# A change to a kernel

A Trainium2 kernel in raw Bass. Each change is traced through the code before it is run; then its result is given, and at the end why.

## The inputs

The reference program's inputs, by name, type and shape:

~~~text
x: float32 [3125, 128]
src: int32 [50000]
dst: int32 [50000]
edge_attr_32: float32 [50000, 32]
L0_gnn_W1: float32 [512, 128]
L0_gnn_b1: float32 [512]
L0_gnn_W2: float32 [128, 512]
L0_gnn_b2: float32 [128]
L1_gnn_epsilon: float32 [1]
L1_gnn_We: float32 [32, 128]
L1_gnn_be: float32 [128]
L1_gnn_W1: float32 [128, 128]
L1_gnn_b1: float32 [128]
L1_gnn_g1: float32 [128]
L1_gnn_beta1: float32 [128]
L1_gnn_W2: float32 [128, 128]
L1_gnn_b2: float32 [128]
L1_gnn_g2: float32 [128]
L1_gnn_beta2: float32 [128]
L2_gnn_W1: float32 [128, 128]
L2_gnn_b1: float32 [128]
L2_gnn_W2: float32 [128, 128]
L2_gnn_b2: float32 [128]
L3_gnn_Mw: float32 [3, 128, 256]
L3_gnn_Mb: float32 [3, 128]
L3_gnn_Uw: float32 [3, 128, 1664]
L3_gnn_Ub: float32 [3, 128]
L3_gnn_bn_g: float32 [3, 128]
L3_gnn_bn_b: float32 [3, 128]
L3_gnn_mix_w: float32 [3, 128, 128]
L3_gnn_mix_b: float32 [3, 128]
L3_gnn_ln_g: float32 [3, 128]
L3_gnn_ln_b: float32 [3, 128]
~~~

## The kernel

This version passes the check below. Parts that the changes do not touch are left out, as marked.

~~~python
from contextlib import ExitStack
import numpy as np
import concourse.bass as bass
from concourse import mybir
F32 = mybir.dt.float32
BF16 = mybir.dt.bfloat16
F16 = mybir.dt.float16
I32 = mybir.dt.int32
ALU = mybir.AluOpType
ACT = mybir.ActivationFunctionType
AX = mybir.AxisListType
RMAX = bass.bass_isa.ReduceOp.max
ds = bass.ds
P = 128
N = 3125
E = 50000
D = 128
NB = -(-N // P)
NP = NB * P
# ... lines 20 to 22 left out
WD = 64
NW = NP // WD
KEYS = NB * WD
LAYERS = 3
GB = 5
NG = NB // GB
# ... lines 29 to 32 left out
CB = 512
NCB = -(-NP // CB)
# ... lines 35 to 44 left out
assert EG - 2 == 3 * sum(ETURNS) and -(-E // P) <= TC * P
EP0 = 3 * EC
V_X3, V_LAYER = 18, 5
S_X3, S_LAYER = 6, 2
MM3 = 5 * NB + 7
CALLS = 5
T = -(-E // P)
EP = P * T
Q = 4
# ... lines 54 to 59 stand in the diff
    return SLABS_LAYER[slot] * layer + CALLS * SLABS[slot]
def gathered_before(layer, slot):
    return layer * sum(16 * len(cols_of(g)) for g in range(slot, GT, RING))
def written_before(layer, slot):
    return 16 * (1 + layer * len(range(slot, GT, RING)))
SLABS = [9, 8, 8]
SLABS_LAYER = [13, 12]
TURNS = (GT - RING) // (2 * RING)
FIRST = RING + 2 * RING * TURNS
assert NB == 2 * TURNS + 3 and FIRST < GT
WEIGHTS = {
    "L0_W1T": [P, HID], "L0_b1": [P, HC], "L0_W2T": [P, HC, D],
    "L1_W1": [P, D], "L1_W2": [P, D], "L1_cols": [P, 7],
    "L2_W1": [P, D], "L2_W2": [P, D],
    "rows": [P, 3, D],
# ... lines 75 to 80 left out
def gnn_kernel(nc, ins, out):
# ... lines 82 to 87 left out
    with ExitStack() as ctx:
# ... lines 89 to 92 left out
        psum = ctx.enter_context(nc.psum_tensor("psum", [P, 8 * 512], F32))
        identity = sb("identity", [P, P], F32)
# ... lines 95 to 106 left out
        weights = {name: sb("w_" + name, shape, F32) for name, shape in WEIGHTS.items()}
# ... lines 108 to 110 left out
        rdeg = sb("rdeg", [P, NB], F32)
# ... lines 112 to 118 left out
        stats = sb("stats", [P, NB, 6], F32)
        mv = sb("mv", [P, NB, 2], F32)
        rstd = sb("rstd", [P, NB], F32)
        std = sb("std", [P, NB], F32)
# ... lines 123 to 129 left out
        eps = sb("eps", [P, 2], F32)
# ... lines 131 to 175 left out
        sums = sbb("sums", [P, NW], F32)
# ... lines 177 to 193 left out
        hs = sb("hs", [P, NB, 6, D], BF16)
        slab = [sb(f"slab{i}", [P, NB * P], BF16) for i in range(3)]
        slab_rest = sb("slab_rest", [P, NB * P], BF16)
        agg = sb("agg", [P, NB, D], F32)
        g = sb("g", [P, NB, D], F32)
        ft = sb("ft", [P, NP], F32)
        ft2 = sb("ft2", [P, NP], F32)
        turned = sb("turned", [P, 2, 4 * D], F32)
# ... lines 202 to 275 left out
        s_ln_stats = sem("s_ln_stats")
        s_ln_std = sem("s_ln_std")
        s_ln_rstd = sem("s_ln_rstd")
        s_ln_x = sem("s_ln_x")
        s_ln_hi = sem("s_ln_hi")
        s_ln_rest = sem("s_ln_rest")
        s_ln_mid = sem("s_ln_mid")
        s_ln_lo = sem("s_ln_lo")
# ... lines 284 to 287 left out
        s_hi = sem("s_hi")
        s_r1 = sem("s_r1")
        s_mid = sem("s_mid")
        s_hs = sem("s_hs")
# ... lines 292 to 296 left out
        s_tr = sem("s_tr")
        s_trc = sem("s_trc")
        s_mm = sem("s_mm")
        s_res = sem("s_res")
        s_xt = sem("s_xt")
# ... lines 302 to 314 left out
        s_rows = sem("s_rows")
        s_group = sem("s_group")
        s_std = sem("s_std")
# ... lines 318 to 323 left out
        s_grp = sem("s_grp")
# ... lines 325 to 343 left out
        s_fin = sem("s_fin")
# ... lines 345 to 362 left out
        def bank(i):
            return psum[:, i * 512:(i + 1) * 512]
        def in_turn(eng, n, body, first=None):
            if first:
                first()
                for s in range(1, n):
                    body(s, s, 0)
            with eng.Fori(1 if first else 0, NB // n) as i:
                for s in range(n):
# ... lines 372 to 377 stand in the diff
                for s in range(3):
                    if past:
                        normal(i - 1, s)
                    if opening and isinstance(i, int) and i == 0 and s == 0:
                        opening()
                    elif body is not None:
                        body(3 * i + s, s, i)
                    if edges:
                        group(3 * i + (first + s), s, i + before, EC)
# ... lines 387 to 411 left out
        def _(sp):
# ... lines 413 to 417 left out
            for name in ONCE:
                sp.dma_start(weights[name][:], ins["in_" + name]).then_inc(s_w, 16)
            def layer_weights(names, l, sem):
                for name in names:
                    v = ins["in_" + name][ds(l, 1)]
                    v = v.rearrange("l p a b -> (l p) a b") if len(v.shape) == 4 else v.rearrange("l p a -> (l p) a")
                    sp.dma_start(weights[name][:], v).then_inc(sem, 16)
# ... lines 425 to 428 left out
            def counts(c, n):
                sp.wait_ge(s_spmm, NB * c + 3)
                sp.sem_inc(s_past, 1)
                flag = sp.value_load(overflow[0:1, 0:1], min_val=0, max_val=1)
# ... lines 433 to 508 left out
        def _(pool):
# ... lines 510 to 544 left out
            nc.gpsimd.affine_select(out=minus_one[:], in_=zeros[:, 0:P], compare_op=ALU.not_equal, fill=-1.0,
                                    base=0, pattern=[[-1, P]], channel_multiplier=1).then_inc(s_const, 1)
# ... lines 547 to 604 left out
        def _(dve):
            made = [0]
            def step(ins_):
                made[0] += 1
                ins_.then_inc(s_dve, 1)
                dve.wait_ge(s_dve, made[0])
# ... lines 611 to 657 left out
            for c in range(TC):
                last = V.tensor_scalar(pick[:, c, :], tile_at[:], lane[:, 0:1], float(c * P), ALU.subtract,
# ... lines 660 to 667 left out
            for k in range(2):
                ins_ = V.tensor_scalar(row_below[:, k * KEYS:(k + 1) * KEYS], key_row[:], last_now[:, k:k + 1], None,
# ... lines 670 to 703 left out
            def blk(tile, b):
                return tile[:, b, :] if len(tile.shape) == 3 else tile[:, b * P:(b + 1) * P]
            def flat(tile):
                return tile[:].rearrange("p b f -> p (b f)")
            groups_done = [0]
            def by_groups(op):
                for b in range(NB):
                    ins_ = op(b)
                    if b % GB == GB - 1:
                        ins_.then_inc(s_group, 1)
                groups_done[0] += NG
                dve.wait_ge(s_group, groups_done[0])
                dve.sem_inc(s_rows, 1)
            def split(n, source, at):
                for i in range(NG):
                    group = slice(GB * i, GB * i + GB)
                    dve.wait_ge(s_hi, NG * n + (i + 1))
                    V.tensor_tensor(agg[:, group, :], source[:, group, :], hs[:, group, at, :],
                                    ALU.subtract).then_inc(s_r1, 1)
                for i in range(NG):
                    group = slice(GB * i, GB * i + GB)
                    dve.wait_ge(s_mid, NG * n + (i + 1))
                    V.tensor_tensor(hs[:, group, at + 2, :], agg[:, group, :], hs[:, group, at + 1, :],
                                    ALU.subtract).then_inc(s_hs, 1)
                dve.wait_ge(s_hs, NG * n + NG)
# ... lines 729 to 741 left out
            def normal_rows(i, part, n=3):
                now = slice(3 * i, 3 * i + n)
                if part == 3:
                    dve.wait_ge(s_fin, 4 * (3 * i + n) + finished[0])
                    for k in range(n):
                        last = V.bn_aggr(row(mv, 3 * i + k), row(stats, 3 * i + k))
                    last.then_inc(s_ln_stats, 1)
                elif part == 0:
                    dve.wait_ge(s_ln_std, i + 1)
                    V.reciprocal(rstd[:, now], std[:, now]).then_inc(s_ln_rstd, 1)
                    dve.wait_ge(s_ln_rstd, i + 1)
                    for k in range(n):
                        last = V.tensor_scalar(row(x, 3 * i + k), row(agg, 3 * i + k), row(mv, 3 * i + k)[:, 0:1],
                                               rstd[:, ds(3 * i + k, 1)], ALU.subtract, ALU.mult)
                    last.then_inc(s_ln_x, 1)
                elif part == 1:
                    dve.wait_ge(s_ln_hi, i + 1)
                    V.tensor_tensor(agg[:, now, :], x[:, now, :], hs[:, now, 3, :], ALU.subtract).then_inc(s_ln_rest, 1)
                else:
                    dve.wait_ge(s_ln_mid, i + 1)
                    V.tensor_tensor(hs[:, now, 5, :], agg[:, now, :], hs[:, now, 4, :], ALU.subtract).then_inc(s_ln_lo, 1)
            def carry_edges():
# ... lines 764 to 770 stand in the diff
                                    AX.X, ALU.add).then_inc(s_agg, 1)
                    dve.wait_ge(s_agg, NB * c + b + 4)
                    for j, next_step in enumerate(finish):
                        if j:
                            dve.wait_ge(s_fin, len(finish) * b + (finished[0] + j))
                        next_step(b, row(agg, b)).then_inc(s_fin, 1)
                if c == 0:
                    beside_edges(dve, c, take, edge_chain)
                elif c == 1:
                    beside_edges(dve, c, take, edge_chain, normal_rows, True)
                    carry_edges()
                    normal_rows(NB // 3, 3, 1)
                    for s in range(3):
# ... lines 784 to 790 stand in the diff
                return lambda b, rows: V.tensor_tensor(rows, rows, row(tile, b), ALU.add)
            def times(col):
                return lambda b, rows: V.tensor_scalar(rows, rows, col[:, ds(b, 1)], None, ALU.mult)
            def layer_norm(source, stds):
                if source is not None:
                    for b in range(NB):
                        last = V.bn_stats(stats[:, b, :], source[:, b, :])
                    step(last)
                for b in range(NB):
                    last = V.bn_aggr(mv[:, b, :], stats[:, b, :])
                last.then_inc(s_rows, 1)
                dve.wait_ge(s_std, stds)
                step(V.reciprocal(rstd[:], std[:]))
            def normalized(target, source):
                return lambda b: V.tensor_scalar(target[:, b, :], source[:, b, :], mv[:, b, 0:1], rstd[:, b:b + 1],
                                                 ALU.subtract, ALU.mult)
            def chunk_stats(source, i):
                return V.bn_stats(cstats[:, i, :], source[:, i * CB:min(N, (i + 1) * CB)])
            def batch_norm(gamma, beta, stds):
                V.bn_aggr(cmv[:], cstats[:].rearrange("p a b -> p (a b)")).then_inc(s_rows, 1)
                dve.wait_ge(s_std, stds)
# ... lines 812 to 814 left out
                V.tensor_tensor(cshift[:], beta, cshift[:], ALU.subtract).then_inc(s_rows, 1)
            def results(base, n, take):
                for b in range(n):
                    dve.wait_ge(s_mm, base + (b + 1))
                    take(b, bank(4 + b % 2)).then_inc(s_res, 1)
            step(V.tensor_scalar(d_self[:], deg[:], 1.0, None, ALU.add))
            V.tensor_scalar(some[:], deg[:], 0.5, None, ALU.is_ge).then_inc(s_rows, 1)
            cols, rows3 = weights["L1_cols"], weights["rows"]
# ... lines 823 to 834 left out
            dve.wait_ge(s_std, 1)
# ... lines 836 to 846 left out
            by_groups(lambda b: V.tensor_scalar(g[:, b, :], x[:, b, :], dinv[:, b:b + 1], None, ALU.mult))
            split(0, g, 0)
            gather_sums(0, plus(g), times(dinv),
                        lambda b, rows: V.tensor_scalar(ft2[:, ds(b * P, P)], iota_p[:], pk[:, ds(b, 1)], None,
                                                        ALU.is_equal))
            dve.sem_inc(s_sel, 1)
            dve.sem_inc(s_rows, 1)
            results(0, NB, lambda b, ps: V.tensor_scalar(g[:, b, :], ps[:, 0:D], dinv[:, b:b + 1], None, ALU.mult))
            dve.wait_ge(s_res, NB)
            dve.sem_inc(s_rows, 1)
            split(1, g, 0)
            gather_sums(1, plus(g),
                        lambda b, rows: V.scalar_tensor_tensor(rows, rows, dinv[:, ds(b, 1)], rows3[:, 0, :],
                                                               ALU.mult, ALU.add),
                        lambda b, rows: V.scalar_tensor_tensor(rows, rows, 0.0, row(x, b), ALU.max, ALU.add),
# ... lines 862 to 878 stand in the diff
                dve.wait_ge(s_mm, 2 * NB + i + 1)
                V.tensor_scalar(ft2[:, c], bank(4 + i % 2)[:, 0:c.stop - c.start], cols[:, 3:4], None,
                                ALU.add).then_inc(s_res, 1)
                dve.wait_ge(s_res, 2 * NB + i + 1)
                last = chunk_stats(ft2, i)
            step(last)
            batch_norm(cols[:, 4:5], cols[:, 5:6], 4)
            for b in range(NB):
                dve.wait_ge(s_mm, 2 * NB + NCB + b + 1)
                V.tensor_tensor(agg[:, b, :], bank(4 + b % 2)[:, 0:D], x[:, b, :], ALU.add).then_inc(s_res, 1)
                dve.wait_ge(s_res, 2 * NB + NCB + b + 1)
                last = V.bn_stats(stats[:, b, :], agg[:, b, :])
            step(last)
# ... lines 892 to 919 stand in the diff
                at = 2048 + 1024 * (i % 2)
                V.tensor_copy(flat(g)[:, GB * D * i:GB * D * (i + 1)], psum[:, at:at + GB * D]).then_inc(s_g, 1)
            def first_indices(l):
                if l:
                    dve.wait_ge(s_run, 2 * T * l)
                for k in range(RING):
                    V.tensor_copy(idx_now[:, k, :], src_pt[:, Q * k:Q * k + Q]).then_inc(s_idx, 1)
            def told_by(ins_):
                made[0] += 1
                ins_.then_inc(s_dve, 1)
# ... lines 930 to 933 left out
            for l in range(LAYERS):
                def told(k):
                    return V_LAYER * l + V_X3 + k
                def take_indices(first, k):
                    n = len(cols_of(k)) if isinstance(first, int) and first == 0 else Q
                    V.tensor_copy(idx_now[:, k % RING, 0:n], src_pt[:, ds(Q * first + Q * k, n)]).then_inc(s_idx, 1)
                dve.wait_ge(s_g, NG * l + NG)
                V.tensor_copy(cstats[:, 0, 0:1], dinv[:, 0:1]).then_inc(s_rows, 1)
                V.tensor_tensor(ft[:], flat(g), flat(g), ALU.mult).then_inc(s_rows, 1)
                dve.wait_ge(s_rows, told(2))
# ... lines 944 to 947 left out
                def both_sums(b, odd):
                    n = NB * l + b
                    dve.wait_ge(s_spmm, n + (NB * 5 + 4))
                    for k in range(2):
                        last = V.tensor_reduce(var_tmp[:, k, :], bank(2 + 2 * odd + k)[:, 0:3 * D].rearrange(
                            "p (s f) -> p f s", s=3), AX.X, ALU.add)
                    last.then_inc(s_agg, 1)
                def variances(b):
# ... lines 956 to 958 left out
                    V.tensor_tensor(var_tmp[:, 1, :], var_tmp[:, 1, :], ft[:, ds(b * D, D)], ALU.add).then_inc(s_var, 1)
# ... lines 960 to 965 left out
                    V.tensor_tensor(var_tmp[:, 3, :], var_tmp[:, 1, :], var_tmp[:, 2, :], ALU.subtract).then_inc(
# ... lines 967 to 970 left out
                def take_part(b):
                    n = NB * l + b
                    u0 = ft2[:, ds(b * D, D)]
                    ps = bank(7)
# ... lines 975 to 985 left out
                def columns(turn, k):
# ... lines 987 to 994 left out
                    for j in range(n):
                        at, rows = run[:, slot, j, :], rows_g[:, slot, j, :]
# ... lines 997 to 1034 left out
                for e, (first_op, then_op) in enumerate(((ALU.add, ALU.max), (ALU.add, ALU.min))):
                    last = V.tensor_tensor_scan(carry_t[:, e, 1:P + 1], mask_turn[:, e, :], bank(0)[:, e * P:(e + 1) * P],
# ... lines 1037 to 1040 left out
                def merge(i, part):
# ... lines 1042 to 1048 left out
                    else:
                        ins_ = V.tensor_tensor(ends[:, at, part - 2, :], ends[:, at, part - 2, :],
# ... lines 1051 to 1054 left out
                for i in range(PAIRS):
                    at = slice(2 * i, min(NB, 2 * i + 2))
                    ps = bank(2 + i % 4).rearrange("p (b s f) -> p b s f", b=2, s=2)[:, 0:at.stop - at.start]
# ... lines 1058 to 1063 left out
                for b in range(NB):
# ... lines 1065 to 1069 left out
                    ps = bank(2 + b % 2)
# ... lines 1071 to 1076 left out
                    if b >= 3 and (b - 3) % (CB // P) == CB // P - 1:
                        dve.wait_ge(s_act, NB * l + (b - 2))
                        last = chunk_stats(flat(edge_sum), (b - 3) // (CB // P))
                dve.wait_ge(s_act, NB * l + NB)
                for i in range((NB - 3) // (CB // P), NCB):
                    last = chunk_stats(flat(edge_sum), i)
# ... lines 1083 to 1111 left out
                for b in range(NB):
                    last = V.bn_aggr(mv[:, b, :], stats[:, b, :])
# ... lines 1114 to 1144 left out
        def _(act):
            A = nc.scalar
# ... lines 1147 to 1159 left out
            with act.Fori(0, NB) as b:
                for h in range(2):
# ... lines 1162 to 1174 left out
                    if h == 0:
                        act.wait_ge(s_prime, 1)
                        act.wait_ge(s_count, b + 1)
                        rows = row_dst[:, ds(b, 1), :].rearrange("p a t -> p (a t)")
                        for k in range(2):
                            last = A.activation(below[:, k, :], rows, ACT.Relu, bias=node[:, k, ds(b, 1)], scale=-1.0,
# ... lines 1181 to 1186 left out
            def split(n, source, at, groups=None, between=None):
                for i in range(NG):
                    group = slice(GB * i, GB * i + GB)
                    if groups is not None:
                        act.wait_ge(s_group, groups + (i + 1))
                    A.copy(hs[:, group, at, :], source[:, group, :]).then_inc(s_hi, 1)
                    if between:
                        between()
                for i in range(NG):
                    group = slice(GB * i, GB * i + GB)
                    act.wait_ge(s_r1, NG * n + (i + 1))
                    A.copy(hs[:, group, at + 1, :], agg[:, group, :]).then_inc(s_mid, 1)
                    if between:
                        between()
            def turned_blocks(trs, trcs, mms, width):
                for b in range(NB):
                    act.wait_ge(s_tr, trs + (b + 1))
                    if b >= 2:
                        act.wait_ge(s_mm, mms + (b - 1))
                    A.copy(turned[:, b % 2, 0:width], bank(b % 2)[:, 0:width]).then_inc(s_trc, 1)
# ... lines 1207 to 1221 left out
            def root_of(rows, target, source, e):
                act.wait_ge(s_rows, rows)
                A.activation(target, source, ACT.Sqrt, bias=eps[:, e:e + 1]).then_inc(s_std, 1)
            act.wait_ge(s_flag, 2)
            act.dma_start(scan_dram[EP:EP + 1, :], far_row[:]).then_inc(s_far, 16)
            act.wait_ge(s_rows, 1)
            A.activation(log4[:], d_self[:], ACT.Ln, bias=ones[:, 0:1])
            A.activation(root[:], d_self[:], ACT.Sqrt).then_inc(s_std, 1)
            split(0, g, 0, groups=0)
            beside_edges(act, 0, None, edge_features)
            cols = weights["L1_cols"]
            for i in range(NB + 1):
                if i < NB:
                    act.wait_ge(s_tr, i + 1)
                    if i >= 2:
                        act.wait_ge(s_hid, i - 1)
                    A.copy(turned[:, i % 2, 0:D], bank(i % 2)[:, 0:D]).then_inc(s_trc, 1)
                if i >= 1:
                    b = i - 1
                    act.wait_ge(s_hid, b + 1)
                    if b >= 2:
                        act.wait_ge(s_mm, b - 1)
                    for k in range(HC):
                        last = A.activation(hidden[:, b % 2, k, :], bank(2 + b % 2)[:, k * P:(k + 1) * P], ACT.Relu,
                                            bias=weights["L0_b1"][:, k:k + 1])
                    last.then_inc(s_hidr, 1)
            act.wait_ge(s_rows, 4)
            sel_groups = [0]
            def copy_sel():
                i = sel_groups[0]
                if i < NG:
                    act.wait_ge(s_sel_turned, i + 1)
                    at = 1024 * (i % 2)
                    A.copy(ft[:, GB * P * i:GB * P * (i + 1)], psum[:, at:at + GB * P]).then_inc(s_sel_copy, 1)
                sel_groups[0] += 1
            def normal_rows(i, part, n=3):
                now = ds(3 * i, n)
                if part == 0:
                    act.wait_ge(s_ln_stats, i + 1)
                    A.activation(std[:, now], mv[:, now, 1:2].rearrange("p b s -> p (b s)"), ACT.Sqrt,
                                 bias=eps[:, 0:1]).then_inc(s_ln_std, 1)
                    act.wait_ge(s_ln_x, i + 1)
                    A.copy(hs[:, now, 3, :], x[:, now, :]).then_inc(s_ln_hi, 1)
                elif part == 1:
                    act.wait_ge(s_ln_rest, i + 1)
                    A.copy(hs[:, now, 4, :], agg[:, now, :]).then_inc(s_ln_mid, 1)
            split(1, g, 0, between=copy_sel)
            beside_edges(act, 1, None, edge_features, normal_rows)
            act.wait_ge(s_eback, 1)
            A.copy(ecarry[:], bank(7)[:, 0:P]).then_inc(s_ecarry, 1)
            for part in range(2):
                normal_rows(NB // 3, part, 1)
            act.sem_inc(s_std, 1)
            def sel_block(b, slot, turn):
# ... lines 1276 to 1284 stand in the diff
                c = slice(i * 512, min(NP, (i + 1) * 512))
                A.activation(ft[:, c], ft[:, c], ACT.Relu, bias=cshift[:, 0:1], scale=cscale[:, 0:1]).then_inc(s_z, 1)
            root_of(10, cstd[:], cmv[:, 1:2], 0)
            act.wait_ge(s_rows, 11)
            for b in range(NB):
                if b >= 2:
                    act.wait_ge(s_mm, 2 * NB + 7 + b - 1)
                A.activation(turned[:, b % 2, 0:D], ft2[:, b * P:(b + 1) * P], ACT.Relu, bias=cshift[:, 0:1],
# ... lines 1293 to 1302 stand in the diff
                A.copy(ft2[:, GB * P * i:GB * P * (i + 1)], psum[:, at:at + GB * P]).then_inc(s_xc, 1)
            for i in range(NG):
                copy_xt(0, i)
            for l in range(LAYERS):
                def told(k):
                    return V_LAYER * l + V_X3 + k
                mms = NB * l + MM3
                taken, turns = [0], [0]
                def take_bu():
                    turns[0] += 1
                    while taken[0] < NB and taken[0] * 4 * NG < turns[0] * NB:
                        b = taken[0]
                        act.wait_ge(s_bu, NB * l + (b + 1))
                        A.copy(edge_sum[:, b, :], bank(6 + b % 2)[:, 0:D])
                        A.copy(ft2[:, b * P:(b + 1) * P], bank(6 + b % 2)[:, D:2 * D]).then_inc(s_ab, 1)
                        taken[0] += 1
                act.wait_ge(s_rows, told(1))
                split(2 * l + 4, g, 0, between=take_bu)
                act.wait_ge(s_rows, told(2))
                split(2 * l + 5, ft[:].rearrange("p (b f) -> p b f", b=NB), 3, between=take_bu)
                assert taken[0] == NB
                def deviations(b):
# ... lines 1325 to 1327 left out
                    A.activation(std_now[:], var_now[:], ACT.Sqrt, bias=eps[:, 1:2]).then_inc(s_std_now, 1)
                def var_turned(b):
# ... lines 1330 to 1334 left out
                    A.copy(vturned[:], bank(6)[:, 0:2 * D]).then_inc(s_vturned, 1)
# ... lines 1336 to 1339 left out
                A.copy(carry[:], bank(1)[:, 0:2 * D]).then_inc(s_carry, 1)
                deviations(NB - 1)
                var_turned(NB - 1)
                for i in range(NB + 2):
                    if i < NB:
                        act.wait_ge(s_tr, NB * l + (4 * NB + i + 1))
                        if i >= 2:
                            act.wait_ge(s_mm, mms + (i - 1))
                        A.copy(turned[:, i % 2, 0:2 * D], bank(i % 2)[:, 0:2 * D]).then_inc(s_trc, 1)
                    if i >= 2:
                        b = i - 2
                        act.wait_ge(s_ut, NB * l + (b + 3))
                        A.mul(edge_sum[:, b, :], bank(4 + b % 2)[:, 0:D], float(np.sqrt(np.float32(1.0 / N)))).then_inc(
# ... lines 1353 to 1362 left out
                def normalize(i):
                    for b in range(GB * i, GB * i + GB):
                        last = A.activation(agg[:, b, :], agg[:, b, :], ACT.Identity, bias=minus_mean[:, b:b + 1],
# ... lines 1366 to 1381 left out
        def _(pe):
# ... lines 1383 to 1426 left out
            def without_first_part(b, h):
                pe.wait_ge(s_prime, 1)
                pe.wait_ge(s_part0, 2 * b + h)
                rows = part_now[0][:].rearrange("p (k h d) -> p k h d", h=2, d=WD)[:, :, 1 - h, :]
# ... lines 1431 to 1434 left out
            def window(b, h, lo, hi, first):
# ... lines 1436 to 1442 left out
                T_.matmul(psum[:, 2048 * h:2048 * h + 1], zeros[:, 0:P], zeros[:, 0:1], start=False, stop=True,
                          skip_group_check=True).then_inc(s_win, 1)
# ... lines 1445 to 1451 left out
                lo = hi
            pe.wait_ge(s_part1, NW + 1)
            pe.wait_ge(s_cum, 1)
            T_.matmul(bank(0)[:, 0:NB], shift[:], cum[:, 1:NB + 1], start=True, stop=False)
            T_.matmul(bank(0)[:, 0:NB], corner[:], cum[:, 0:NB], start=False, stop=True).then_inc(s_before, 1)
            without_first_part(NB, 0)
            def sums(c, n):
                flag = pe.value_load(overflow[0:1, 0:1], min_val=0, max_val=1)
# ... lines 1460 to 1474 stand in the diff
                                 skip_group_check=True)
                with pe.If(flag > 0):
                    pe.wait_ge(s_prime, 1)
                    pe.wait_ge(s_slab_rest, 16 * (NB * c + b) + 16)
                    for k in range(NB):
                        for ps, at in zip(banks, ats):
                            mm = T_.matmul(ps[:, 0:3 * D], slab_rest[:, k * P:(k + 1) * P],
                                          hs[:, k, at:at + 3, :].rearrange("p s f -> p (s f)"), start=False,
                                          stop=False, skip_group_check=True)
                    mm.then_inc(s_rest_used, 1)
                if c == 2:
                    pe.wait_ge(s_prime, 1)
                    pe.wait_ge(s_sel_now, b + 1)
                    T_.matmul(banks[0][:, 0:D], hidden[:, 0, slot, :], ecarry[:], start=False, stop=False,
                              skip_group_check=True)
                k = NB - 1
                for ps, at in zip(banks, ats):
                    mm = T_.matmul(ps[:, 0:3 * D], counts[:, k * P:(k + 1) * P],
                                  hs[:, k, at:at + 3, :].rearrange("p s f -> p (s f)"), start=False, stop=True,
                                  skip_group_check=True)
                mm.then_inc(s_spmm, 1)
# ... lines 1496 to 1503 left out
            def turn(b, source, trcs):
                if b >= 2:
                    pe.wait_ge(s_trc, trcs + (b - 1))
                T_.transpose(bank(b % 2)[:, 0:P], source[:, b, :], identity[:]).then_inc(s_tr, 1)
            def turned_products(source, trcs, ress, product):
                for i in range(NB + 1):
                    if i < NB and source is not None:
                        turn(i, source, trcs)
                    if i >= 1:
                        b = i - 1
                        pe.wait_ge(s_trc, trcs + (b + 1))
# ... lines 1515 to 1522 stand in the diff
            pe.wait_ge(s_we3, 16)
            one, first = sums(0, 0)
            beside_edges(pe, 0, one, edge_products, opening=first)
            pe.wait_ge(s_rows, 3)
            for i in range(NB + 2):
                if i < NB:
                    turn(i, agg, 0)
                if 1 <= i <= NB:
                    b = i - 1
                    pe.wait_ge(s_trc, b + 1)
                    if b >= 2:
                        pe.wait_ge(s_hidr, b - 1)
                    for k in range(HC):
                        mm = T_.matmul(bank(2 + b % 2)[:, k * P:(k + 1) * P], weights["L0_W1T"][:, k * P:(k + 1) * P],
                                      turned[:, b % 2, 0:P], start=True, stop=True, skip_group_check=True)
                    mm.then_inc(s_hid, 1)
                if i >= 2:
                    b = i - 2
                    pe.wait_ge(s_hidr, b + 1)
                    if b >= 2:
                        pe.wait_ge(s_res, b - 1)
# ... lines 1544 to 1546 left out
                    mm.then_inc(s_mm, 1)
            pe.wait_ge(s_sel, 1)
            for i in range(NG):
                if i >= 2:
                    pe.wait_ge(s_sel_copy, i - 1)
                for j in range(GB):
                    at, b = 1024 * (i % 2) + j * P, GB * i + j
                    mm = T_.transpose(psum[:, at:at + P], ft2[:, b * P:(b + 1) * P], identity[:])
                mm.then_inc(s_sel_turned, 1)
            pe.wait_ge(s_sel_copy, NG)
            one, first = sums(1, 1)
            beside_edges(pe, 1, one, edge_products, opening=first)
            pe.wait_ge(s_ef, ET + NT)
            pe.wait_ge(s_erun, EP0 + T)
            T_.transpose(bank(6)[:, 0:P], esum[:, (EG - 1) % 3, EL - 1, :], identity[:]).then_inc(s_etr, 1)
            pe.wait_ge(s_ecarry_t, 1)
            T_.transpose(bank(7)[:, 0:P], ecarry_t[:, 0:P], identity[:]).then_inc(s_eback, 1)
# ... lines 1564 to 1573 stand in the diff
                if i >= 2:
                    pe.wait_ge(s_res, 2 * NB + i - 1)
                T_.matmul(bank(4 + i % 2)[:, 0:c.stop - c.start], weights["L1_W2"][:], ft[:, c], start=True,
# ... lines 1577 to 1596 stand in the diff
                        at = 1024 * (i % 2) + j * P
                        mm = T_.transpose(psum[:, at:at + P], x[:, GB * i + j, :], identity[:])
                    mm.then_inc(s_xt, 1)
                def source_part(k):
                    pe.wait_ge(s_xc, NG * l + (k + 1))
                    if k >= 2:
                        pe.wait_ge(s_g, NG * l + (k - 1))
                    for j in range(GB):
                        at, b = 2048 + 1024 * (k % 2) + j * D, GB * k + j
                        mm = T_.matmul(psum[:, at:at + D], ft2[:, b * P:(b + 1) * P], weights["M"][:, 0:D],
                                      start=True, stop=True, skip_group_check=True)
# ... lines 1608 to 1621 left out
                pe.wait_ge(s_hs, 10 * l + 30)
                flag = pe.value_load(overflow[0:1, 0:1], min_val=0, max_val=1)
                def turn_var(b):
# ... lines 1625 to 1628 left out
                    T_.transpose(bank(6)[:, P:2 * P], var_now[:], identity[:]).then_inc(s_vtr, 1)
# ... lines 1630 to 1698 left out
                def add_shift(j):
                    n = min(NB, 4 * j + 4) - 4 * j
                    T_.matmul(bank(j)[:, 0:n * D].rearrange("p (b f) -> p b f", f=D), ones16,
                             row_three.unsqueeze(1).to_broadcast([P, n, D]), start=False, stop=True,
                             skip_group_check=True).then_inc(s_mixed, 1)
# ... lines 1704 to 1781 left out
~~~

## The check

Each version is built for the chip and then run in the instruction-level simulator with its race detector on. The run must end, and the outputs must be finite and agree with the reference within bounds. A version can fail by a data race, a semaphore race, a deadlock, NaN or inf, wrong values, a read of memory that it has not written, or a refusal by the build. The simulator fills memory that was never written with NaN and refuses most reads of bytes that still belong to an earlier tile.

## Change 1, to the kernel above

~~~diff
--- before.py
+++ after.py
@@ -54,6 +54,7 @@
 GT = -(-T // Q)
 RING = 4
 PAIRS = -(-NB // 2)
+FINISHED = {2: 7 * NB, 3: 9 * NB, 4: 11 * NB}
 def cols_of(g):
     return range(Q * g, min(T, Q * g + Q))
 def loads_before(layer, slot):
@@ -372,6 +373,8 @@
                     body(n * i + s, s, i)
             for s in range(NB % n):
                 body(NB // n * n + s, s, NB // n)
+        def turned_at(b):
+            return turned[:, b % 3 // 2, b % 3 % 2 * P:b % 3 % 2 * P + P]
         def beside_edges(eng, c, body, group, normal=None, unroll=False, opening=None):
             first, before = (3 * sum(ETURNS[0:c]), sum(ETURNS[0:c]))
             def turn(i, edges, past):
@@ -764,7 +767,7 @@
                 dve.wait_ge(s_etr, 1)
                 V.tensor_tensor_scan(ecarry_t[:, 1:P + 1], same_turn[:], bank(6)[:, 0:P], ecarry_t[:, 0:1], ALU.mult,
                                      ALU.add).then_inc(s_ecarry_t, 1)
-            def gather_sums(c, *finish):
+            def gather_sums(c, *finish, behind=None, late=0):
                 def take(b, slot, turn):
                     dve.wait_ge(s_spmm, NB * c + b + 4)
                     V.tensor_reduce(row(agg, b), bank(slot)[:, 0:3 * D].rearrange("p (s f) -> p f s", s=3),
@@ -784,7 +787,10 @@
                         normal_rows(NB // 3, s, 1)
                     dve.wait_ge(s_ln_lo, NB // 3 + 1)
                 else:
-                    in_turn(dve, 3, take)
+                    for b in range(NB + late):
+                        if b < NB:
+                            take(b, b % 3, b // 3)
+                        behind(b)
                 finished[0] += len(finish) * NB
                 dve.wait_ge(s_fin, finished[0])
             def plus(tile):
@@ -862,17 +868,23 @@
                         lambda b, rows: V.bn_stats(row(stats, b), rows))
             dve.sem_inc(s_rows, 2)
             dve.wait_ge(s_eends, 16 * NB)
+            def result_of(base, r, take):
+                dve.wait_ge(s_mm, base + (r + 1))
+                take(r, bank(3 + r % 3)[:, P:2 * P]).then_inc(s_res, 1)
+                dve.wait_ge(s_res, base + (r + 1))
+            def first_hidden(b):
+                r = b - 3
+                if r >= 0:
+                    result_of(NB, r, lambda r, ps: V.tensor_scalar(blk(ft, r), ps, cols[:, 0:1], None, ALU.add))
+                    if r % (CB // P) == CB // P - 1 or r == NB - 1:
+                        ins_ = chunk_stats(ft, r // (CB // P))
+                        if r == NB - 1:
+                            step(ins_)
             gather_sums(2, plus(edge_sum),
                         lambda b, rows: V.scalar_tensor_tensor(rows, row(x, b), one_eps[:, 0:1], rows,
-                                                               ALU.mult, ALU.add))
+                                                               ALU.mult, ALU.add),
+                        behind=first_hidden, late=3)
             dve.sem_inc(s_rows, 1)
-            for i in range(NCB):
-                for b in range(i * CB // P, min(NB, (i + 1) * CB // P)):
-                    dve.wait_ge(s_mm, NB + (b + 1))
-                    V.tensor_scalar(blk(ft, b), bank(4 + b % 2)[:, 0:D], cols[:, 0:1], None, ALU.add).then_inc(s_res, 1)
-                dve.wait_ge(s_res, NB + (b + 1))
-                last = chunk_stats(ft, i)
-            step(last)
             batch_norm(cols[:, 1:2], cols[:, 2:3], 3)
             for i in range(NCB):
                 c = slice(i * CB, min(NP, (i + 1) * CB))
@@ -892,28 +904,42 @@
             layer_norm(None, 5)
             by_groups(normalized(x, agg))
             split(2, x, 0)
-            gather_sums(3, plus(x), times(rdeg))
-            dve.sem_inc(s_rows, 1)
-            results(3 * NB + 7, NB, lambda b, ps: V.tensor_tensor(g[:, b, :], ps[:, 0:D], rows3[:, 1, :], ALU.add))
-            dve.wait_ge(s_res, 4 * NB + 7)
-            for i in range(NG):
-                rows = g[:, GB * i:GB * i + GB, :]
-                V.scalar_tensor_tensor(rows, rows, 0.01, rows, ALU.mult, ALU.max).then_inc(s_group, 1)
-            groups_done[0] += NG
-            dve.wait_ge(s_group, groups_done[0])
-            dve.sem_inc(s_rows, 1)
-            split(3, g, 0)
-            gather_sums(4, plus(g), times(rdeg))
-            dve.sem_inc(s_rows, 1)
-            for b in range(NB):
-                dve.wait_ge(s_mm, 4 * NB + NCB + b + 1)
-                V.tensor_tensor(agg[:, b, :], bank(4 + b % 2)[:, 0:D], rows3[:, 2, :], ALU.add).then_inc(s_res, 1)
-                dve.wait_ge(s_res, 4 * NB + NCB + b + 1)
-                step(V.tensor_tensor(agg[:, b, :], agg[:, b, :], x[:, b, :], ALU.add))
-                last = V.bn_stats(stats[:, b, :], agg[:, b, :])
-            step(last)
-            layer_norm(None, 6)
-            by_groups(normalized(x, agg))
+            ahead = NB // 3 + 1
+            def leaky_and_split(b):
+                r = b - 3
+                if 0 <= r < NB:
+                    result_of(3 * NB + NCB, r, lambda r, ps: V.tensor_tensor(g[:, r, :], ps, rows3[:, 1, :], ALU.add))
+                    V.scalar_tensor_tensor(g[:, r, :], g[:, r, :], 0.01, g[:, r, :], ALU.mult, ALU.max).then_inc(
+                        s_ln_x, 1)
+                r = b - 4
+                if 0 <= r < NB:
+                    dve.wait_ge(s_ln_hi, ahead + r + 1)
+                    V.tensor_tensor(agg[:, r, :], g[:, r, :], hs[:, r, 3, :], ALU.subtract).then_inc(s_ln_rest, 1)
+                r = b - 5
+                if 0 <= r < NB:
+                    dve.wait_ge(s_ln_mid, ahead + r + 1)
+                    V.tensor_tensor(hs[:, r, 5, :], agg[:, r, :], hs[:, r, 4, :], ALU.subtract).then_inc(s_ln_lo, 1)
+            gather_sums(3, plus(x), times(rdeg), behind=leaky_and_split, late=5)
+            dve.wait_ge(s_ln_lo, ahead + NB)
+            dve.sem_inc(s_r1, NG)
+            dve.sem_inc(s_hs, NG)
+            dve.sem_inc(s_rows, 2)
+            def layer_out(b):
+                r = b - 3
+                if 0 <= r < NB:
+                    result_of(4 * NB + NCB, r, lambda r, ps: V.tensor_tensor(agg[:, r, :], ps, rows3[:, 2, :], ALU.add))
+                    step(V.tensor_tensor(agg[:, r, :], agg[:, r, :], x[:, r, :], ALU.add))
+                    step(V.bn_stats(stats[:, r, :], agg[:, r, :]))
+                    V.bn_aggr(mv[:, r, :], stats[:, r, :]).then_inc(s_ln_stats, 1)
+                r = b - 4
+                if 0 <= r < NB:
+                    dve.wait_ge(s_ln_std, ahead + r + 1)
+                    step(V.reciprocal(rstd[:, r:r + 1], std[:, r:r + 1]))
+                    V.tensor_scalar(x[:, r, :], agg[:, r, :], mv[:, r, 0:1], rstd[:, r:r + 1], ALU.subtract,
+                                    ALU.mult).then_inc(s_ln_x, 1)
+            gather_sums(4, plus(g), times(rdeg), behind=layer_out, late=4)
+            dve.wait_ge(s_ln_x, ahead + 2 * NB)
+            dve.sem_inc(s_rows, 3)
             lrows, lcols = weights["L3_rows"], weights["L3_cols"]
             def take_g(l, i):
                 dve.wait_ge(s_gm, NG * l + i + 1)
@@ -1276,9 +1302,17 @@
                 act.wait_ge(s_prime, 1)
                 act.wait_ge(s_spmm, NB * 2 + b + 1)
                 A.copy(hidden[:, 0, slot, :], ft[:, ds(b * P, P)]).then_inc(s_sel_now, 1)
+            def copy_turned(b, trs, mms):
+                act.wait_ge(s_tr, trs + (b + 1))
+                if b >= 3:
+                    act.wait_ge(s_mm, mms + (b - 2))
+                A.copy(turned_at(b), bank(3 + b % 3)[:, 0:P]).then_inc(s_trc, 1)
             act.wait_ge(s_sel_copy, NG)
-            in_turn(act, 3, sel_block)
-            turned_blocks(NB, NB, NB, D)
+            for i in range(NB + 2):
+                if i < NB:
+                    sel_block(i, i % 3, i // 3)
+                if i >= 2:
+                    copy_turned(i - 2, NB, NB)
             root_of(8, cstd[:], cmv[:, 1:2], 0)
             act.wait_ge(s_rows, 9)
             for i in range(7):
@@ -1293,10 +1327,28 @@
                              scale=cscale[:, 0:1]).then_inc(s_trc, 1)
             root_of(12, std[:], mv[:, :, 1], 0)
             split(2, x, 0, groups=NG)
-            turned_blocks(2 * NB, 3 * NB, 3 * NB + 7, D)
-            split(3, g, 0, groups=2 * NG)
-            turned_blocks(3 * NB, 4 * NB, 4 * NB + 7, D)
-            root_of(17, std[:], mv[:, :, 1], 0)
+            ahead = NB // 3 + 1
+            for i in range(NB + 3):
+                if i < NB:
+                    copy_turned(i, 2 * NB, 3 * NB + NCB)
+                r = i - 2
+                if 0 <= r < NB:
+                    act.wait_ge(s_ln_x, ahead + r + 1)
+                    A.copy(hs[:, r, 3, :], g[:, r, :]).then_inc(s_ln_hi, 1)
+                r = i - 3
+                if r >= 0:
+                    act.wait_ge(s_ln_rest, ahead + r + 1)
+                    A.copy(hs[:, r, 4, :], agg[:, r, :]).then_inc(s_ln_mid, 1)
+            act.sem_inc(s_hi, NG)
+            act.sem_inc(s_mid, NG)
+            for i in range(NB + 2):
+                if i < NB:
+                    copy_turned(i, 3 * NB, 4 * NB + NCB)
+                r = i - 2
+                if r >= 0:
+                    act.wait_ge(s_ln_stats, ahead + r + 1)
+                    A.activation(std[:, r:r + 1], mv[:, r, 1:2], ACT.Sqrt, bias=eps[:, 0:1]).then_inc(s_ln_std, 1)
+            act.sem_inc(s_std, 1)
             def copy_xt(l, i):
                 act.wait_ge(s_xt, NG * l + i + 1)
                 at = 1024 * (i % 2)
@@ -1460,15 +1512,18 @@
                 def one(b, slot, turn, halves=None):
                     pe.wait_ge(s_slab[slot], 16 * (SLABS[slot] * c + turn) + 16)
                     pe.wait_ge(s_agg, NB * c + b + 1)
-                    count_products(pe, [bank(slot)], [3 if c == 2 else 0], slab[slot], range(NB - 1), flag, c, b, slot,
-                                   halves)
+                    count_products(pe, [bank(slot)], [3 if c in (2, 4) else 0], slab[slot], range(NB - 1), flag, c, b,
+                                   slot, halves)
                 def first():
                     one(0, 0, 0, n)
                 return one, first
             def count_products(pe, banks, ats, counts, ks, flag, c, b, slot=0, halves=None):
                 for k in ks:
                     if halves is not None and k % GB == 0:
-                        pe.wait_ge(s_hs, NG * halves + k // GB + 1)
+                        if c == 4:
+                            pe.wait_ge(s_ln_lo, NB // 3 + 1 + k + GB)
+                        else:
+                            pe.wait_ge(s_hs, NG * halves + k // GB + 1)
                     for ps, at in zip(banks, ats):
                         T_.matmul(ps[:, 0:3 * D], counts[:, k * P:(k + 1) * P],
                                  hs[:, k, at:at + 3, :].rearrange("p s f -> p (s f)"), start=(k == 0), stop=False,
@@ -1515,8 +1570,24 @@
                         if b >= 2:
                             pe.wait_ge(s_res, ress + (b - 1))
                         product(bank(4 + b % 2), turned[:, b % 2, 0:P]).then_inc(s_mm, 1)
+            def with_products(c, one, first, trcs, ress, product):
+                for b in range(NB + 2):
+                    if b == 0 and first:
+                        first()
+                    elif b < NB:
+                        one(b, b % 3, b // 3)
+                    if 1 <= b <= NB:
+                        r = b - 1
+                        pe.wait_ge(s_fin, FINISHED[c] + 2 * r + 2)
+                        if r >= 3:
+                            pe.wait_ge(s_res, ress + (r - 2))
+                        T_.transpose(bank(3 + r % 3)[:, 0:P], agg[:, r, :], identity[:]).then_inc(s_tr, 1)
+                    if b >= 2:
+                        r = b - 2
+                        pe.wait_ge(s_trc, trcs + (r + 1))
+                        product(bank(3 + r % 3)[:, P:2 * P], turned_at(r)).then_inc(s_mm, 1)
             def from_rows(w, width):
-                return lambda ps, t: T_.matmul(ps[:, 0:width], t, w, start=True, stop=True)
+                return lambda ps, t: T_.matmul(ps[:, 0:width], t, w, start=True, stop=True, skip_group_check=True)
             pe.wait_ge(s_rows, 1)
             pe.wait_ge(s_w, 16 * (1 + len(ONCE)))
             pe.wait_ge(s_rows, 2)
@@ -1564,10 +1635,9 @@
             pe.wait_ge(s_ecarry, 1)
             pe.wait_ge(s_sel_copy, NG)
             pe.wait_ge(s_ln_lo, NB // 3 + 1)
-            in_turn(pe, 3, sums(2, 0)[0])
-            pe.wait_ge(s_rows, 7)
-            turned_products(agg, NB, NB, lambda ps, t: T_.matmul(ps[:, 0:P], weights["L1_W1"][:], t,
-                                                                start=True, stop=True))
+            with_products(2, sums(2, 0)[0], None, NB, NB,
+                          lambda ps, t: T_.matmul(ps, weights["L1_W1"][:], t, start=True, stop=True,
+                                                  skip_group_check=True))
             for i in range(7):
                 c = slice(i * 512, min(NP, (i + 1) * 512))
                 pe.wait_ge(s_z, i + 1)
@@ -1577,20 +1647,18 @@
                          stop=True).then_inc(s_mm, 1)
             pe.wait_ge(s_rows, 11)
             turned_products(None, 2 * NB, 2 * NB + 7, lambda ps, t: T_.transpose(ps[:, 0:P], t, identity[:]))
-            in_turn(pe, 3, *sums(3, 2))
-            pe.wait_ge(s_rows, 14)
-            turned_products(agg, 3 * NB, 3 * NB + 7, from_rows(weights["L2_W1"][:], D))
-            in_turn(pe, 3, *sums(4, 3))
-            pe.wait_ge(s_rows, 16)
-            turned_products(agg, 4 * NB, 4 * NB + 7, from_rows(weights["L2_W2"][:], D))
+            with_products(3, *sums(3, 2), 3 * NB, 3 * NB + NCB, from_rows(weights["L2_W1"][:], D))
+            with_products(4, *sums(4, 3), 4 * NB, 4 * NB + NCB, from_rows(weights["L2_W2"][:], D))
             for l in range(LAYERS):
                 def told(k):
                     return V_LAYER * l + V_X3 + k
-                pe.wait_ge(s_rows, V_X3)
                 pe.wait_ge(s_lm, 16 * l + 16)
                 trcs = NB * l + 5 * NB
                 def turn_x(i):
-                    pe.wait_ge(s_grp, NG * l + (i + 1))
+                    if l:
+                        pe.wait_ge(s_grp, NG * l + (i + 1))
+                    else:
+                        pe.wait_ge(s_ln_x, NB // 3 + 1 + NB + GB * (i + 1))
                     if i >= 2:
                         pe.wait_ge(s_xc, NG * l + (i - 1))
                     for j in range(GB):
~~~

### Trace

1. The hunks, in order.
- `FINISHED`: `s_fin` bases 175, 225, 275 for c = 2, 3, 4.
- `turned_at(b)`: three slots of `turned`.
- `gather_sums` gains `behind` and `late`; for c ≥ 2 the loop is unrolled.
- `result_of`, `first_hidden`: DVE reads `bank(3 + r % 3)[:, P:2 * P]`, writes `ft`, `cstats`; `s_mm`, `s_res`.
- `leaky_and_split`, `layer_out`: `g`, `agg`, `hs[:, r, 5]`, `stats`, `mv`, `rstd`, `x`; `s_ln_*`; lumps on `s_r1`, `s_hs`, `s_rows`.
- ACT `copy_turned`: bank 3..5 `[0:P]` into `turned_at`, interleaved with `sel_block`.
- ACT loops for c = 3, 4: `hs[:, r, 3]`, `hs[:, r, 4]`, `std`; lumps on `s_hi`, `s_mid`, `s_std`.
- PE `one`: c = 4 reads `hs` at 3 and waits on `s_ln_lo`.
- PE `with_products`: transposes and products in banks 3..5.
- PE c = 2, 3, 4 call it; the waits on `s_rows` 7, 14, 16 and `V_X3` go; `turn_x` for l = 0 waits on `s_ln_x`.

2. `s_fin`. The finish lists hold 3, 4, 2, 2 steps, so the bases are 7·25, 9·25, 11·25, matching `FINISHED`. `FINISHED[c] + 2 * r + 2` is the second step of row r: 177 for c = 2, r = 0, and 325 for c = 4, r = 24. This replaces the removed waits on `s_rows` 7, 14, 16 row by row.

3. Totals kept for later code. `s_rows`: five increments removed (14 to 18), and 2 + 3 added, ending at 18 = `V_X3`. `s_hi`, `s_mid`, `s_r1`, `s_hs` go from 15 to 20, so split 4 waits from 21 and `s_hs` reaches 30 after split 5. `s_std` gets one in place of `root_of(17, ...)`. Each lump follows waits that come after the earlier increments of that semaphore. `s_group` loses 10; DVE counts through `groups_done`.

4. `s_ln_*`. c = 1 leaves 9 on each (i = 0..8), and `ahead` = 9. `s_ln_x` runs 10..34 in c = 3 and 35..59 in c = 4; the final wait is 9 + 50 = 59. `s_ln_hi`, `rest`, `mid`, `lo`, `stats`, `std` run 10..34. PE for c = 4 waits 14 at k = 0 (rows 0..4) and 34 at k = 20 (rows to 24, covering the last `k = NB - 1`). The numbers agree.

5. Banks inside `with_products`. Row r uses bank 3, 4, 5, 3, ...; r = 24 uses bank 3. The chain is transpose, `s_tr`, ACT copy, `s_trc`, product, `s_mm`, DVE read, `s_res`. The transpose of r = 3 waits `ress + 1`, the result of r = 0; r = 24 waits `ress + 22`, the result of r = 21. Rows 0..2 wait on `s_fin`, which DVE raises after its own earlier `s_res` waits. Bases: `s_tr` 25, 50, 75; `s_trc` 25, 75, 100; `s_mm` and `s_res` 25, 82, 107. The product has `start=True, stop=True` and nothing accumulates afterwards, so clearing the bank's bits is harmless.

6. `turned_at`: b = 0, 1, 2 give `[0, 0:128]`, `[0, 128:256]`, `[1, 0:128]`. `s_mm ≥ mms + (b - 2)` is the product of b − 3, the slot's last reader. For b < 3 the wait on `s_tr` names a transpose issued after the earlier readers, and the Trainium skill, "TensorE: Matmul & The Clock Gate", states that matmuls end in program order.

7. Does `first_hidden` overwrite `ft` block r before `sel_block(r)` has read it? PE waits `s_sel_now ≥ b + 1` before raising `s_spmm`; DVE's `take(r)` waits on that, and the write comes three trips later. `chunk_stats` follows the `s_res` wait in `result_of`; r = 24 gives chunk 6, columns 3072:3125, then `step`. Ordered.

8. `hs`, `agg`, `g`, `x`. In c = 3 PE reads `hs` 0..2 while 3..5 are written; the last readers of 3..5 were the c = 2 products, long complete. `agg[:, r]` is rewritten after `result_of` saw `s_mm`, hence after its transpose. c = 4 starts after `s_ln_lo ≥ 34`. In `layer_out` each read of a fresh value has `s_res`, a `step` or `s_ln_std` before it. All operands are VectorE or ScalarE with one PSUM input at most.

9. Deadlock? At ACT trip i in c = 3: `s_ln_x` of row i − 2 comes from DVE trip i + 1, which needs `s_spmm` of i + 1 (PE trip i + 1, behind product i − 2, whose copy ACT made at trip i − 2), plus `hi` of i − 3 and `mid` of i − 4, both from ACT trip i − 1. c = 4 has the same shape with `stats` and `std`. In c = 2, `one(i)` needs `sel_block(i)`, which stands behind the copy of i − 3, transposed at PE trip i − 2. Every wait points backwards, the tails included.

10. The removed `pe.wait_ge(s_rows, V_X3)`. It placed all `turn_x` transposes after DVE's last PSUM read. Now `turn_x(0)` waits 39 (row 4 of `x`) and `turn_x(1)` waits 44 (row 9). The `x` rows are covered.
- `turn_x(0)` writes columns 0..639, banks 0 and 1. PE waited `s_fin ≥ 325`, after the last reduce from bank 0. Closed.
- `turn_x(1)` has `at = 1024 + j * P`; j = 4 gives 1536..1663, which is `bank(3)[:, 0:128]`. ACT's copy of those bytes for r = 24 is covered by `s_trc ≥ 125` before the last product.
- That last product writes `bank(3)[:, 128:256]` and raises `s_mm` to 132. DVE reads it at trip 27 and raises `s_res` to 132. Does PE wait for that read? Its highest `s_res` wait is 107 + 22 = 129. `s_ln_x ≥ 44` was met at DVE trip 13. The `s_xc` wait applies only `if i >= 2`.
- So the transpose into bank 3 and DVE's read of bank 3, on all 128 partitions, have no printed order. The Trainium skill, "PSUM — Partial Sum Buffer", states that two engines on one bank and quadrant collide even at disjoint columns. The timing is close as well: the transpose is the tenth PE instruction after the product that releases DVE.
- The calls of `turn_x` and `source_part`, and the issue point of the DMA behind `s_lm`, are in lines left out.

11. `source_part(k)` writes banks 4 to 7 after `s_xc ≥ k + 1`. ACT's `copy_xt` stands behind `s_ln_stats ≥ 34`, raised after `result_of` for r = 24, so these writes and ACT's reads of bank 3 are in order. `take_g` rewrites `g` after `s_ln_x ≥ 59`. No buffer is added.

12. Weighing. Counts, slots and wait chains of steps 2 to 9 close. One pair stays open in the printed lines: the fifth transpose of `turn_x(1)` against DVE's read of row 24's result in bank 3. The bytes are disjoint, so values would agree; the failure depends on the conflict being judged by bank, and a `source_part(0)` placed before `turn_x(1)` would close it through `s_xc`. The forecast is a PSUM bank conflict reported as a data race.

Verdict before the run: it fails with a data race (chance of passing: 36 in 100).

### Result

The version failed with a data race.

~~~text
PsumBankConflict: PSUM bank conflict (core 0): DVE READ(psum) and the earlier PE WRITE(psum) both use PSUM bank 3, partitions 0-31, and nothing orders them: the earlier instruction is PE instruction #6001 and engine DVE is only synchronized with PE instructions through #5991.
Prior Instruction I-23242 :  PE Matmult out=[dt.float32@psum_set+1536:[[4096, 128], [1, 128]]] in=[dt.float32@identity_set:[[128, 128], [1, 128]], dt.float32@x_set+1152:[[3200, 128], [1, 128]]] start_tensor_calc=True stop_tensor_calc=True is_transpose=True tile_size=(128, 128) tile_position=(0, 0)  update:S[s_xt]++1
Current Instruction I-5779 : DVE TensorTensor wait:S[s_mm]>=132 out=[dt.float32@agg_set+3072:[[3200, 128], [1, 128]]] in=[dt.float32@psum_set+1664:[[4096, 128], [1, 128]], dt.float32@w_rows_set+256:[[384, 128], [1, 128]]] op=AluOpType.add  update:S[s_res]++1
~~~

## Trying a fix

Step 10 of the trace found this fault. PE #6001 is the fifth transpose of `turn_x(1)`, writing column 1536 of bank 3. The DVE TensorTensor waiting for `s_mm` 132 reads column 1664 there, as row 24's `result_of`. PE must wait for `s_res` 132; the removed `V_X3` wait did that.

~~~diff
--- before.py
+++ after.py
@@ -1660,4 +1660,6 @@
                     else:
                         pe.wait_ge(s_ln_x, NB // 3 + 1 + NB + GB * (i + 1))
+                        if i == 1:
+                            pe.wait_ge(s_res, 5 * NB + NCB)
                     if i >= 2:
                         pe.wait_ge(s_xc, NG * l + (i - 1))
~~~

The new count is 5 * 25 + 7 = 132, raised by DVE's last read of bank 3, so every write of `turn_x(1)` now follows it. `turn_x(0)` stays early in banks 0 and 1. DVE reaches row 24 with help only from ACT's copies and `Sqrt` activations and from PE work already issued, so no cycle appears. The remaining risk is a second conflict behind this one, in left-out code that had leaned on the removed `V_X3` wait. Chance of passing: 80 in 100.

The patched version passed the check.

The run confirms that the one added wait closes the reported conflict and that no second one lay behind it in the check; the patched version was not run on a chip. The patch cures the fault. It gives up a little overlap: the first four transposes of `turn_x(1)` write bank 2 alone, yet they too now wait for row 24's read. `turn_x(0)` keeps its early start. The columns 1536 and 1664 named before the patch count from the start of `psum`; within bank 3 they are columns 0 and 128.

## Why change 1 failed

The rule comes from the Trainium skill, "PSUM — Partial Sum Buffer": two engines on one bank and quadrant at once collide even at disjoint columns. On a chip, harm comes when the two overlap: status 1004, and the reader mostly gets wrong data. In the passing kernel `pe.wait_ge(s_rows, V_X3)` held all `turn_x` transposes behind DVE's last PSUM read.

The trace in hindsight. Step 10 decided it, and its numbers 39, 44, 129, 132 and 1536 recount correctly. One claim in step 12 is false for a chip: "The bytes are disjoint, so values would agree"; the PSUM page says that readers that collide on a bank mostly get wrong data. Step 10 left open the unprinted calls of `turn_x` and `source_part` and the wait on `s_lm`. The message settles these: #5991 and #6001 are ten apart, which matches five transposes each for `turn_x(0)` and `turn_x(1)` with no `source_part(0)` between them, and nothing orders the pair. Two more claims are loose, without effect on the verdict. Step 8's "c = 4 starts after `s_ln_lo ≥ 34`" holds for DVE's loop only, since PE's first products of c = 4 start at `s_ln_lo ≥ 14`, as step 4 says. Step 9 asks too much for `s_ln_x` of row i − 2: DVE raises it before it waits for the `hi` of i − 3 and the `mid` of i − 4, so it needs only the `hi` of i − 4 and the `mid` of i − 5.

To carry over. When a wait for a whole phase is replaced by per-row waits on the input data, list the PSUM banks that the next TensorE instructions write and check each against the last VectorE or ScalarE reads and writes of the earlier phase, by bank and 32-partition quadrant and not by column.
